# A change to a kernel

A Trainium2 kernel in raw Bass. Each change is traced through the code before it is run; then its result is given, and at the end why.

## The inputs

From the reference program:

~~~python
kernel_name = 'mk_flamingo_gated_d1_seqx_r4_4faa87'
~~~

The reference program's inputs, by name, type and shape:

~~~text
x: float32 [8, 512, 256]
ctx_1024: float32 [8, 512, 256]
g_xattn: float32 [1]
g_ffn: float32 [1]
L0_xattn_wq: float32 [256, 256]
L0_xattn_bq: float32 [256]
L0_xattn_wk: float32 [256, 256]
L0_xattn_bk: float32 [256]
L0_xattn_wv: float32 [256, 256]
L0_xattn_bv: float32 [256]
L0_xattn_wo: float32 [256, 256]
L0_xattn_bo: float32 [256]
L0_xattn_pos_bias: float32 [512, 512]
L0_xattn_gamma: float32 [256]
L0_xattn_beta: float32 [256]
L0_xattn_w1: float32 [256, 1024]
L0_xattn_b1: float32 [1024]
L0_xattn_w2: float32 [1024, 256]
L0_xattn_b2: float32 [256]
L0_ffn_W_r: float32 [256, 256]
L0_ffn_W_k: float32 [256, 256]
L0_ffn_W_v: float32 [256, 256]
L0_ffn_mu_r: float32 [256]
L0_ffn_mu_k: float32 [256]
~~~

## The kernel

This version passes the check below. Parts that the changes do not touch are left out, as marked.

~~~python
from contextlib import ExitStack
import concourse.bass as bass
from concourse import mybir
F32 = mybir.dt.float32
F32R = mybir.dt.float32r
ALU = mybir.AluOpType
ACT = mybir.ActivationFunctionType
AX_X = mybir.AxisListType.X
P = 128
BATCH = 8
T = 512
D = 256
# ... lines 13 to 15 left out
TT = T // P
DC = D // P
# ... lines 18 to 21 left out
WIN = 2 * P
FAR = 64 + TT
FIN_DVE = 3
FIRST_DVE = 2
NU = 8
# ... lines 27 to 30 left out
def window(j):
    return min(max(j * P - BAND, 0), T - WIN)
def flamingo_gated_block(nc, A_x, A_ctx, A_vec, A_rows, A_far, A_pos, A_wk, A_wq, A_wv, A_wo,
                         A_w1, A_w2, A_fk, A_fr, A_fv, out):
    ctx = ExitStack()
    with ctx:
        def sb(name, cols, dt=F32):
            return ctx.enter_context(nc.sbuf_tensor(name, [P, cols], dt))[:, :]
        def sem(name):
            return ctx.enter_context(nc.semaphore(name))
        ident = sb("ident", P)
# ... lines 42 to 54 left out
        w_hi = [sb(f"w_hi{u}", unit_cols[u], F32R) for u in range(NU)]
        w_lo = [sb(f"w_lo{u}", unit_cols[u], F32R) for u in range(NU)]
        ew_hi = sb("ew_hi", TT * WIN, F32R)
        ew_lo = sb("ew_lo", TT * WIN, F32R)
        tile_rows = sb("tile_rows", TT * FAR, F32R)
        far_c = sb("far_c", T, F32R)
        c_col = sb("c_col", TT)
        sums_r = [sb(f"sums_r{part}", D, F32R) for part in range(2)]
        ek_sums = sb("ek_sums", DC * TT)
        ek_rows = sb("ek_rows", DC * 96)
        pos_nmax = sb("pos_nmax", TT)
        emb = [sb(f"emb{p}", TT * D) for p in range(2)]
        norm = sb("norm", TT * D)
        emb_hi, emb_lo = sb("emb_hi", DC * T, F32R), sb("emb_lo", DC * T, F32R)
# ... lines 69 to 71 left out
        ek_hi, ek_lo = sb("ek_hi", TT * D, F32R), sb("ek_lo", TT * D, F32R)
        y_hi, y_lo = ek_hi, ek_lo
        ev_hi, ev_lo = sb("ev_hi", TT * D, F32R), sb("ev_lo", TT * D, F32R)
        sq_hi, sq_lo = ev_hi, ev_lo
        res = sb("res", TT * D)
# ... lines 77 to 83 left out
        x1 = sb("x1", TT * D)
        xn_t = sb("xn_t", DC * (T + 1))
        x_in = sb("x_in", TT * D)
        xk = sb("xk", DC * T)
        xk_hi, xk_lo = sb("xk_hi", DC * T, F32R), sb("xk_lo", DC * T, F32R)
        xr = sb("xr", DC * T)
        far_in = xr[:, 0:2 * TT * FAR]
        xr_hi, xr_lo = hid_hi[0], hid_lo[0]
        out_sb = sb("out_sb", TT * D)
        stage = [hid[0], hid[1], x1, out_sb]
        UNIT_STAGE = [0, 1, 0, 1, 2, 3, 2, 3]
# ... lines 95 to 103 left out
        ps = ctx.enter_context(nc.psum_tensor("ps", [P, 4 * PAIR], F32))
        def bank(pair, b=0, n=512):
            o = pair * PAIR + 512 * b
            return ps[:, o:o + n]
        def pair(k):
            return ps[:, k * PAIR:(k + 1) * PAIR]
        x_landed, ctx_landed, again_landed, out_stored = (sem("x_landed"), sem("ctx_landed"), sem("again_landed"),
                                                             sem("out_stored"))
        vec_landed, rows_landed, far_landed = sem("vec_landed"), sem("rows_landed"), sem("far_landed")
        tile_rows_done, c_col_done, far_masked, far_turned = (sem("tile_rows_done"), sem("c_col_done"),
                                                              sem("far_masked"), sem("far_turned"))
        far_hi_done, far_lo_done = sem("far_hi_done"), sem("far_lo_done")
        ek_summed, ek_rows_done = sem("ek_summed"), sem("ek_rows_done")
        sums_done, sums_hi_done, sums_lo_done = sem("sums_done"), sem("sums_hi_done"), sem("sums_lo_done")
# ... lines 118 to 124 stand in the diff
        mv_done = {k: sem(f"mv_{k}_done") for k in KINDS}
        ve_done = {k: sem(f"ve_{k}_done") for k in KINDS}
        rs_done = {k: sem(f"rs_{k}_done") for k in KINDS}
        nmr_done = {k: sem(f"nmr_{k}_done") for k in KINDS}
        norm_done = {k: sem(f"norm_{k}_done") for k in ("head", "mid", "fin")}
        emb_bo_done, ff_sum_done = sem("emb_bo_done"), sem("ff_sum_done")
        a_scaled_done, a_rows_done = sem("a_scaled_done"), sem("a_rows_done")
        emb_done, emb_turned, emb_hi_done, emb_lo_done = (sem("emb_done"), sem("emb_turned"), sem("emb_hi_done"),
                                                          sem("emb_lo_done"))
        k_done, kmax_done, kbias_done = sem("k_done"), sem("kmax_done"), sem("kbias_done")
        ek_done, v_done, q_done, val_done, exp_q_done = (sem("ek_done"), sem("v_done"), sem("q_done"), sem("val_done"),
                                                         sem("exp_q_done"))
        ek_turned, ek_hi_done, ek_lo_done = sem("ek_turned"), sem("ek_hi_done"), sem("ek_lo_done")
        ev_done, ev_hi_done, ev_lo_done = sem("ev_done"), sem("ev_hi_done"), sem("ev_lo_done")
        den_done, num_done, den_read, recip_done = sem("den_done"), sem("num_done"), sem("den_read"), sem("recip_done")
        y_done, y_hi_done, y_lo_done = sem("y_done"), sem("y_hi_done"), sem("y_lo_done")
        wo_half_done, fv_half_done = sem("wo_half_done"), sem("fv_half_done")
        res_half_done, emb_half_done = sem("res_half_done"), sem("emb_half_done")
        wo_done, res_done, mid_turned = sem("wo_done"), sem("res_done"), sem("mid_turned")
        a_hi_done, a_lo_done = sem("a_hi_done"), sem("a_lo_done")
        beta_w1_done, b1_done = sem("beta_w1_done"), sem("b1_done")
# ... lines 146 to 154 left out
        relu_k_done, sq_done, sq_hi_done, sq_lo_done, tanh_r_done = (sem("relu_k_done"), sem("sq_done"), sem("sq_hi_done"),
                                                                   sem("sq_lo_done"), sem("tanh_r_done"))
# ... lines 157 to 160 left out
        def most(count, top):
            return min(count, top) if isinstance(count, int) else count
        def has(n):
            return not isinstance(n, int) or 0 <= n < BATCH
        def f32(ap):
            return ap.bitcast(F32)
        def tile(ap, a, n=D):
            return ap[:, a * n:(a + 1) * n]
        def low(eng, dst, src, hi, ready, count, done):
            eng.wait_ge(ready, count)
            eng.tensor_tensor(dst, src, f32(hi), ALU.subtract).then_inc(done, 1)
# ... lines 172 to 175 left out
        def y_low(eng, n):
            low(eng, y_lo, y, y_hi, y_hi_done, n + 1, y_lo_done)
        def sq_low(eng, n):
            low(eng, sq_lo, xk, sq_hi, sq_hi_done, n + 1, sq_lo_done)
        def make_emb(eng, n, p):
            eng.wait_ge(ctx_landed, 16 * (n + 1))
            eng.wait_ge(norm_done["head"], TT * (n + 1))
            eng.tensor_tensor(emb[p], x_in, emb[p], ALU.add).then_inc(emb_done, 1)
        def is_last(n):
            return isinstance(n, int) and n == BATCH - 1
        def delta_buf(n):
            return x_beta if is_last(n) else out_sb
        def delta_of(eng, n, chunks=range(DC)):
# ... lines 189 to 192 left out
            for c in chunks:
                o = c * (T + 1)
                eng.wait_ge(xn_t_done, DC * n + c + 1)
                eng.tensor_tensor(tile(delta_buf(n), c, T), xn_t[:, o + 1:o + 1 + T], xn_t[:, o:o + T],
                                  ALU.subtract).then_inc(delta_done, 1)
        def key_pair(n):
            return 1 if is_last(n) else 0
        def xr_of(n):
            return gate_q if is_last(n) else xr
        def out_of(n):
            return xr_of(n) if is_last(n) else out_sb
# ... lines 204 to 213 stand in the diff
            return a.rearrange("b (a p) d -> p b a d", p=P)[:, bass.ds(n, 1)]
        W1_UNITS = (2, 3)
        SQUARES = {0: (A_wk, A_wq), 1: (A_wv, A_wo), 6: (A_fk, A_fr), 7: (A_fv,)}
        def load_unit(eng, u):
            dst = stage[UNIT_STAGE[u]]
# ... lines 219 to 231 left out
        def _(sp):
            def batch_dma(sb_tile, dram, n):
                return sb_tile.rearrange("p (b a d) -> p b a d", b=1, a=TT), rows_of(dram, n)
            def load_x(n):
                after(sp, emb_done, n)
                sp.dma_start(*batch_dma(x_in, A_x, n)).then_inc(x_landed, 16)
            def load_ctx(n, p):
                after(sp, res_done, n - 1)
                after(sp, emb_done, n)
                sp.dma_start(*batch_dma(emb[p], A_ctx, n)).then_inc(ctx_landed, 16)
            def load_again(n):
                after(sp, x1_done, TT * n)
                sp.dma_start(*batch_dma(x_beta, A_x, n)).then_inc(again_landed, 16)
            def store(n):
                sp.wait_ge(out_done, n + 1)
                sp.dma_start(rows_of(out, n), out_sb.rearrange("p (b a d) -> p b a d", b=1, a=TT)).then_inc(out_stored, 16)
            load_x(0)
# ... lines 249 to 275 stand in the diff
            load_again(BATCH - 1)
            store(BATCH - 2)
            for h in range(2):
                sp.wait_ge(out_done, BATCH + h)
                sp.dma_start(rows_of(out, BATCH - 1)[:, :, 2 * h:2 * h + 2],
                             tile(out_of(BATCH - 1), h, PAIR // 2).rearrange("p (b a d) -> p b a d", b=1, a=2)).then_inc(out_stored, 16)
            sp.wait_ge(out_stored, 16 * (BATCH + 1))
        @block.gpsimd
        def _(pool):
            def stats(kind, n):
# ... lines 286 to 304 left out
            def scale_a(n, p):
                pool.wait_ge(norm_done["mid"], TT * (n + 1))
                after(pool, out_done, n - 1)
                after(pool, ff_sum_done, DC * (n - 1))
                with_row(a_rows[p], norm, gamma_rows, ALU.mult, a_scaled_done)
# ... lines 310 to 315 stand in the diff
                add_row(emb[p], bo_rows, emb_bo_done)
            def x_plus_beta(n):
                pool.wait_ge(dve_const, 3)
                pool.wait_ge(again_landed, 16 * (n + 1))
                add_row(x_beta, beta_t, x_beta_done)
            def ev_low(n):
                low(pool, ev_lo, val, ev_hi, ev_hi_done, n + 1, ev_lo_done)
            pool.memset(ident, 0.0).then_inc(ident_set, 1)
# ... lines 324 to 330 left out
            stats("head", 0)
            for u in range(2):
                v = stage[2 + u].rearrange("p (a j) -> p a j", a=2)
                pool.wait_ge(pos_landed[u], 16)
                pool.affine_select(out=v, in_=v, compare_op=ALU.is_gt, fill=0.0, base=BAND + 2 * u * P,
                                   pattern=[[P, 2], [-1, T]], channel_multiplier=1).then_inc(pos_masked, 1)
# ... lines 337 to 375 stand in the diff
            x_plus_beta(b)
            xr_low(pool, a)
            stats("ff", b)
            pool.wait_ge(relu_k_done, a + 1)
            pool.tensor_tensor(xk, xk, xk, ALU.mult).then_inc(sq_done, 1)
            stats("fin", b)
        @block.vector
        def _(dve):
# ... lines 384 to 396 left out
            def head_stats(n):
                dve.wait_ge(x_landed, 16 * (n + 1))
                row_stats("head", n, x_in)
# ... lines 400 to 402 left out
            def key_max(n, src=1):
# ... lines 404 to 409 left out
                for c in range(DC):
                    bk = vec[:, C_BK + c:C_BK + c + 1]
                    dve.tensor_scalar(kbias[:, c:c + 1], neg_kmax[:, c:c + 1], bk, bk, ALU.subtract, ALU.add
                                      ).then_inc(kbias_done, 1)
            def pos_max(u):
                dve.wait_ge(pos_masked, 2 * u + 2)
                dve.tensor_reduce(pos_nmax[:, 2 * u:2 * u + 2], stage[2 + u].rearrange("p (a j) -> p a j", a=2), AX_X,
                                  ALU.max, negate=True).then_inc(pos_max_done, 1)
            def keep_values(n, src=1):
# ... lines 419 to 425 stand in the diff
                                  bv, ALU.add).then_inc(val_done, 1)
            def sum_keys(n):
                after(dve, ek_rows_done, n)
                for c in range(DC):
                    dve.wait_ge(ek_done, DC * n + c + 1)
# ... lines 431 to 434 left out
                dve.tensor_copy(ek_rows.rearrange("p (c k r) -> p c k r", c=DC, k=3)[:, :, :, 0:TT],
                                ek_sums.rearrange("p (c k j) -> p c k j", c=DC, k=1).to_broadcast([P, DC, 3, TT])
                                ).then_inc(ek_rows_done, 1)
            def keys_low(n):
                dve.wait_ge(ek_hi_done, n + 1)
                dve.tensor_tensor(ek_lo, pair(0), f32(ek_hi), ALU.subtract).then_inc(ek_lo_done, 1)
            def weigh_values(n):
                dve.wait_ge(val_done, n + 1)
                dve.tensor_tensor(val, pair(0), val, ALU.mult).then_inc(ev_done, 1)
            def unit_low(u):
                dve.wait_ge(w_hi_done, u + 1)
                n = unit_cols[u]
                raw, hi, lo = stage[UNIT_STAGE[u]][:, :n], f32(w_hi[u])[:, :n], w_lo[u][:, :n]
# ... lines 448 to 456 stand in the diff
                dve.tensor_tensor(r[64:FAR], bank(2, part, D)[64:FAR], f32(r)[64:FAR], ALU.subtract).then_inc(sums_lo_done, 1)
            def recip(n, c):
                dve.wait_ge(den_done, DC * n + c + 1)
                dve.wait_ge(exp_q_done, DC * n + c + 1)
                if c == 0:
                    dve.wait_ge(ek_turned, n + 1)
                dve.scalar_tensor_tensor(out=tile(y, c, T), in0=tile(gate_q, c, T), scalar=1.0, in1=bank(1, c),
                                         op0=ALU.add, op1=ALU.mult).then_inc(den_read, 1)
                dve.wait_ge(den_read, DC * n + c + 1)
                dve.reciprocal(tile(y, c, T), tile(y, c, T)).then_inc(recip_done, 1)
            def make_y(n):
                for c in range(DC):
                    dve.wait_ge(num_done, DC * n + c + 1)
                    dve.wait_ge(recip_done, DC * n + c + 1)
                    dve.tensor_tensor(tile(y, c, T), bank(2, c), tile(y, c, T), ALU.mult).then_inc(y_done, 1)
            def scale_ff(n):
# ... lines 473 to 478 left out
                    dve.scalar_tensor_tensor(out=tile(x1_of(n), a), in0=tile(res, a), scalar=mv["ff"][:, 2 * a:2 * a + 1],
                                             in1=gamma_t, op0=ALU.subtract, op1=ALU.mult).then_inc(scaled_done, 1)
# ... lines 481 to 485 left out
                    dve.scalar_tensor_tensor(out=tile(x1_of(n), a), in0=tile(x1_of(n), a), scalar=rs["ff"][:, a:a + 1],
                                             in1=tile(x_beta, a), op0=ALU.mult, op1=ALU.add).then_inc(x1_done, 1)
# ... lines 488 to 494 left out
            def ff_stats(n, between=None):
                dve.wait_ge(ff_sum_done, DC * (n + 1))
                row_stats("ff", n, res, between)
            def fin_stats(n):
                dve.wait_ge(x1_done, TT * (n + 1))
                row_stats("fin", n, x1_of(n))
# ... lines 501 to 505 left out
            def normalise_mid(n):
                after(dve, fin_turned, DC * (n - 1))
                dve.wait_ge(nmr_done["mid"], n + 1)
                normalise_tiles("mid", res, range(TT - FIRST_DVE, TT))
            def normalise_fin(n):
                dve.wait_ge(mid_turned, most(n + 2, BATCH))
                dve.wait_ge(a_scaled_done, most(n + 2, BATCH))
                dve.wait_ge(nmr_done["fin"], n + 1)
                normalise_tiles("fin", x1_of(n), range(FIN_DVE))
# ... lines 515 to 557 left out
                        dve.bn_stats(tile(st["mid"], a, HD), tile(res, a)).then_inc(st_done["mid"], 1)
# ... lines 559 to 561 left out
                    dve.bn_aggr(tile(mv["mid"], a, 2), tile(st["mid"], a, HD)).then_inc(mv_done["mid"], 1)
            def a_low(n):
                dve.wait_ge(a_hi_done, DC * (n + 1))
                dve.tensor_tensor(a_lo, pair(2), f32(a_hi), ALU.subtract).then_inc(a_lo_done, 1)
            def make_b1():
                dve.wait_ge(beta_w1_done, 1)
                dve.tensor_tensor(b1, bank(3, 0, HC), vec[:, C_B1:C_B1 + HC], ALU.add).then_inc(b1_done, 1)
                dve.wait_ge(b1_done, 1)
                dve.tensor_scalar(neg_b1, b1, -1.0, None, ALU.mult).then_inc(neg_b1_done, 1)
# ... lines 571 to 583 left out
            dve.wait_ge(nmr_done["head"], 1)
            normalise_tiles("head", x_in, range(TT - FIRST_DVE, TT))
            dve.wait_ge(ctx_landed, 16)
            dve.wait_ge(norm_done["head"], TT)
            for h in range(2):
                v = tile(emb[0], h, 2 * D)
                dve.tensor_tensor(v, tile(x_in, h, 2 * D), v, ALU.add
                                  ).then_inc(*((emb_half_done, 1) if h == 0 else (emb_done, 1)))
# ... lines 592 to 629 stand in the diff
                if has(a):
                    mix_k(a)
                if has(d):
                    emb_low(d)
# ... lines 634 to 698 stand in the diff
            a, b = BATCH - 2, BATCH - 1
            hidden_low(b, 2)
# ... lines 701 to 703 left out
            hidden_low(b, 3)
# ... lines 705 to 727 left out
        def _(act):
            def normalise_tile(kind, src, a):
                act.activation(tile(x_in if kind == "head" else norm, a), tile(src, a), ACT.Identity, bias=nmr[kind][:, a:a + 1],
                               scale=rs[kind][:, a:a + 1]).then_inc(norm_done[kind], 1)
# ... lines 732 to 751 left out
            def emb_high(n):
                act.wait_ge(emb_turned, n + 1)
                act.activation(emb_hi, pair(0), ACT.Copy).then_inc(emb_hi_done, 1)
            def exp_keys(n, src=1):
                act.wait_ge(kbias_done, DC * (n + 1))
                after(act, y_lo_done, n)
                for c in range(DC):
                    act.activation(tile(ek_t, c, T), bank(src, c), ACT.Exp, bias=kbias[:, c:c + 1]).then_inc(ek_done, 1)
# ... lines 760 to 765 left out
            def ek_high(n):
                act.wait_ge(ek_turned, n + 1)
                after(act, wo_done, n)
                act.activation(ek_hi, pair(0), ACT.Copy).then_inc(ek_hi_done, 1)
            def sums_high(n, part):
                act.wait_ge(sums_done, 2 * n + part + 1)
                if part == 0:
                    after(act, num_done, DC * n)
                act.activation(sums_r[part][0:FAR], bank(2, part, D)[0:FAR], ACT.Copy).then_inc(sums_hi_done, 1)
            def ev_high(n):
                act.wait_ge(ev_done, n + 1)
                after(act, fv_done, n - 2)
                act.activation(ev_hi, val, ACT.Copy).then_inc(ev_hi_done, 1)
# ... lines 779 to 798 left out
            def square_high(n):
                act.wait_ge(sq_done, n + 1)
                act.wait_ge(num_done, most(DC * (n + 3), DC * BATCH))
                act.activation(sq_hi, xk, ACT.Copy).then_inc(sq_hi_done, 1)
            def y_high(n):
                act.wait_ge(y_done, DC * (n + 1))
                act.activation(y_hi, y, ACT.Copy).then_inc(y_hi_done, 1)
            def a_high(n):
                after(act, w1_done, NQ * n)
                act.wait_ge(mid_turned, n + 1)
                for c in range(DC):
# ... lines 810 to 816 stand in the diff
                for b in range(2):
                    m = 2 * q + b
                    act.activation(tile(hid_hi[q % 2], b, T), bank(HP[q], b), ACT.Relu,
# ... lines 820 to 833 left out
            act.wait_ge(nmr_done["head"], 1)
            for a in range(TT - FIRST_DVE):
                normalise_tile("head", x_in, a)
            unit_high(0)
            emb_high(0)
            act.wait_ge(vec_landed, 16)
# ... lines 840 to 918 stand in the diff
                    ev_high(d)
            run_steps(act, step)
            a, b = BATCH - 2, BATCH - 1
            hidden_high(b, 2)
# ... lines 923 to 938 left out
        def _(pe):
            def mm(o, s, m, start, stop):
                return pe.matmul(o, s, m, start=start, stop=stop, skip_group_check=True)
# ... lines 942 to 954 left out
            def unit(u, k):
                return w_hi[u][:, 512 * k:512 * (k + 1)], w_lo[u][:, 512 * k:512 * (k + 1)]
# ... lines 957 to 1001 left out
            def turn_emb(n, p):
                pe.wait_ge(emb_done, n + 1)
                after(pe, ev_done, n)
                turn(0, emb[p], emb_turned)
            def keys(n, dst=1):
                pe.wait_ge(emb_hi_done, n + 1)
                if dst == 1:
                    after(pe, den_read, DC * n)
                channels_out(dst, unit(0, 0), emb_hi, emb_lo, emb_lo_done, n + 1, k_done)
# ... lines 1011 to 1017 left out
            def values(n, dst=1):
                if dst == 1:
                    pe.wait_ge(exp_q_done, DC * (n + 1))
                rows_out(dst, unit(1, 0), emb_hi, emb_lo, emb_lo_done, n + 1, v_done)
            def turn_keys(n):
                pe.wait_ge(emb_lo_done, n + 1)
                relus_read(NQ * (n - 1) + 1)
                turn_back(0, ek_t, ek_turned)
            def near(dst, c, part, ew, first=False):
                for j in range(TT):
                    o = bank(dst, c)[:, window(j):window(j) + WIN]
                    for w in ew:
# ... lines 1030 to 1043 stand in the diff
                    after(pe, xn_t_done, DC * (n - 1))
                    relus_read(NQ * (n - 1) + 2)
                    pe.wait_ge(ek_rows_done, n + 1)
                    for c in range(DC):
                        last = pe.transpose(bank(2, 0)[0:FAR, c * P:(c + 1) * P], ek_rows[:, 96 * c:96 * c + FAR], ident)
                else:
                    o = bank(2, 1, D)[0:FAR]
                    for p in (hi, lo):
                        if p is lo:
                            pe.wait_ge(lo_ready, n + 1)
                        for j in range(TT):
                            last = mm(o, tile(tile_rows, j, FAR), tile(p, j), p is hi and j == 0, p is lo and j == TT - 1)
                last.then_inc(sums_done, 1)
                if part == 1:
                    near(dst, 0, lo, (ew_hi,))
# ... lines 1059 to 1073 stand in the diff
                for m in range(HC):
                    for k in range(DC):
                        last = mm(bank(3, 0)[:, m:m + 1], stage[UNIT_STAGE[W1_UNITS[k]]][:, m * P:(m + 1) * P],
                                  vec[:, C_BETA + k:C_BETA + k + 1], m == 0 and k == 0, m == HC - 1 and k == DC - 1)
                last.then_inc(beta_w1_done, 1)
            def hidden(n, q, hi_count=None):
# ... lines 1080 to 1087 left out
                for b in range(2):
                    m = 2 * q + b
                    for k in range(DC):
                        last = mm(bank(HP[q], b), w_hi[2 + k][:, m * P:(m + 1) * P], tile(a_lo, k, T), False, k == DC - 1)
                last.then_inc(w1_done, 1)
            def add_hidden(n, q):
# ... lines 1094 to 1110 left out
                for a in range(TT):
                    last = add(hi_only, hid_lo[r], a, True)
# ... lines 1113 to 1115 left out
            def turn_fin(n):
                pe.wait_ge(norm_done["fin"], TT * (n + 1))
                relus_read(most(NQ * (n + 1) + 2, NQ * BATCH))
                turn(2, norm, fin_turned, by_chunk=True)
            def ffn_k(n):
                pe.wait_ge(emb_lo_done, most(n + 4, BATCH))
                channels_out(key_pair(n), unit(6, 0), xk_hi, xk_lo, xk_lo_done, n + 1, fk_done, xk_hi_done, DC * n)
            def ffn_r(n):
                pe.wait_ge(y_done, most(DC * (n + 3), DC * BATCH))
                pe.wait_ge(xn_t_done, DC * (n + 1))
                pe.wait_ge(xr_hi_done, n + 1)
                rows_out(2, unit(6, 1), xr_hi, xr_lo, xr_lo_done, n + 1, fr_done)
            def ffn_v(n, between=None):
# ... lines 1129 to 1135 stand in the diff
                for c in range(DC):
                    for a in range(2 * h, 2 * h + 2):
# ... lines 1138 to 1233 stand in the diff
            pe.wait_ge(den_read, DC * BATCH)
            hidden(b, 3)
            add_hidden(b, 2)
            add_hidden(b, 3)
# ... lines 1238 to 1240 left out
            pe.wait_ge(sq_done, a + 1)
            pe.wait_ge(tanh_r_done, a + 1)
            ffn_v(a, lambda: turn_fin(b))
            pe.wait_ge(hid_lo_done, 2 * NQ * BATCH)
# ... lines 1245 to 1283 left out
~~~

## The check

Each version is built for the chip and then run in the instruction-level simulator with its race detector on. The run must end, and the outputs must be finite and agree with the reference within bounds. A version can fail by a data race, a semaphore race, a deadlock, NaN or inf, wrong values, a read of memory that it has not written, or a refusal by the build. The simulator fills memory that was never written with NaN and refuses most reads of bytes that still belong to an earlier tile.

## Change 1, to the kernel above

~~~diff
--- before.py
+++ after.py
@@ -118,7 +118,9 @@
         unit_landed = [sem(f"unit_landed{u}") for u in range(NU)]
         pos_landed = [sem(f"pos_landed{u}") for u in range(2)]
         ident_set, const_set, dve_const, act_const = sem("ident_set"), sem("const_set"), sem("dve_const"), sem("act_const")
-        w_hi_done, w_lo_done = sem("w_hi_done"), sem("w_lo_done")
+        w_hi_done = sem("w_hi_done")
+        w_lo_done = [sem(f"w_lo_done{u}") for u in range(NU)]
+        emb_raw_done = sem("emb_raw_done")
         pos_masked, pos_max_done, pos_exp_done = sem("pos_masked"), sem("pos_max_done"), sem("pos_exp_done")
         pos_turned, ew_hi_done, ew_lo_done = sem("pos_turned"), sem("ew_hi_done"), sem("ew_lo_done")
         st_done = {k: sem(f"st_{k}_done") for k in KINDS}
@@ -204,10 +206,10 @@
         def x1_of(n):
             return emb[BATCH % 2] if is_last(n) else x1
         def run_steps(eng, step):
-            for n in range(BATCH):
+            for n in range(1, BATCH):
                 step(n, n % 2)
         def ew_window(j):
-            return bank(2 + j // 2, j % 2)[:, window(j):window(j) + WIN]
+            return pair(2)[:, j * WIN:(j + 1) * WIN]
         HP = [0, 2, 0, 1]
         block = ctx.enter_context(nc.Block())
         def rows_of(a, n):
@@ -249,27 +251,28 @@
             load_ctx(0, 0)
             load_unit(sp, 0)
             sp.dma_start(vec, A_vec).then_inc(vec_landed, 16)
+            load_x(1)
+            load_ctx(1, 1)
             sp.dma_start(far_in, A_far).then_inc(far_landed, 16)
             for k, row in ((4, bv_rows), (2, bo_rows), (0, gamma_t), (0, gamma_rows), (1, beta_t), (3, bias_rows)):
                 sp.dma_start(row, A_rows[:, k * D:(k + 1) * D]).then_inc(rows_landed, 16)
-            load_x(1)
-            load_ctx(1, 1)
             for u in (2, 3):
-                sp.wait_ge(w_lo_done, u - 1)
+                sp.wait_ge(w_lo_done[u - 2], 1)
                 load_unit(sp, u)
             sp.wait_ge(pos_turned, 2)
             load_unit(sp, 4)
             load_unit(sp, 5)
+            load_x(2)
+            load_ctx(2, 0)
+            for u in (6, 7):
+                sp.wait_ge(w_lo_done[u - 2], 1)
+                load_unit(sp, u)
             def step(i, p):
                 if has(i - 1):
                     load_again(i - 1)
                 if has(i + 2):
                     load_x(i + 2)
                     load_ctx(i + 2, p)
-                if isinstance(i, int) and i == 0:
-                    for u in (6, 7):
-                        sp.wait_ge(w_lo_done, u - 1)
-                        load_unit(sp, u)
                 if has(i - 2):
                     store(i - 2)
             run_steps(sp, step)
@@ -310,6 +313,9 @@
             def finish_a(n, p):
                 pool.wait_ge(a_scaled_done, n + 1)
                 add_row(a_rows[p], bias_rows, a_rows_done)
+            def unit_low(u):
+                pool.wait_ge(w_hi_done, u + 1)
+                pool.tensor_tensor(w_lo[u], stage[UNIT_STAGE[u]], f32(w_hi[u]), ALU.subtract).then_inc(w_lo_done[u], 1)
             def emb_plus_bo(n, p):
                 pool.wait_ge(emb_turned, n + 1)
                 pool.wait_ge(rows_landed, 16 * 6)
@@ -337,39 +343,43 @@
                 pool.wait_ge(pos_masked, 2 * u + 1)
                 pool.affine_select(out=v, in_=v, compare_op=ALU.is_gt, fill=0.0, base=BAND - 2 * u * P,
                                    pattern=[[-P, 2], [1, T]], channel_multiplier=-1).then_inc(pos_masked, 1)
+            stats("head", 1)
             emb_plus_bo(0, 0)
-            stats("head", 1)
             make_emb(pool, 1, 1)
+            ev_low(0)
+            low(pool, emb_lo, xk, emb_hi, emb_raw_done, 1, emb_lo_done)
+            unit_low(4)
+            emb_plus_bo(1, 1)
+            unit_low(5)
+            stats("mid", 0)
+            scale_a(0, 0)
+            stats("head", 2)
+            make_emb(pool, 2, 0)
+            pool.wait_ge(dve_const, 4)
             def step(i, p):
                 a, b, d, e = i - 2, i - 1, i + 1, i + 2
                 ev_low(i)
                 if has(a):
                     delta_of(pool, a)
-                if has(a):
                     xk_low(pool, a)
                     xr_low(pool, a)
                 if has(d):
                     emb_plus_bo(d, 1 - p)
-                if i > 0:
-                    y_low(pool, i)
-                    if has(e):
-                        stats("head", e)
+                y_low(pool, i)
+                if has(e):
+                    stats("head", e)
                 if has(a):
                     sq_low(pool, a)
-                if has(b):
-                    finish_a(b, 1 - p)
-                    x_plus_beta(b)
+                finish_a(b, 1 - p)
+                x_plus_beta(b)
                 stats("mid", i)
                 scale_a(i, p)
                 if is_last(i):
                     finish_a(i, p)
                 if has(e):
-                    if i == 0:
-                        stats("head", e)
                     make_emb(pool, e, p)
-                if has(b):
-                    stats("ff", b)
-                    stats("fin", b)
+                stats("ff", b)
+                stats("fin", b)
             run_steps(pool, step)
             a, b = BATCH - 2, BATCH - 1
             pool.wait_ge(norm_done["fin"], TT * BATCH - TT)
@@ -419,7 +429,7 @@
                 dve.wait_ge(v_done, n + 1)
                 after(dve, scaled_done, TT * (n - 1))
                 after(dve, norm_done["mid"], TT * n)
-                if isinstance(n, int) and n == 0:
+                if n == 0:
                     dve.wait_ge(rows_landed, 16 * 6)
                 bv = bv_rows.rearrange("p (o d) -> p o d", o=1).to_broadcast([P, TT, D])
                 dve.tensor_tensor(val.rearrange("p (a d) -> p a d", a=TT), pair(src).rearrange("p (a d) -> p a d", a=TT),
@@ -448,9 +458,9 @@
                 if u in W1_UNITS:
                     k = u - W1_UNITS[0]
                     dve.scalar_tensor_tensor(out=lo, in0=raw, scalar=vec[:, C_GAMMA + k:C_GAMMA + k + 1], in1=hi,
-                                             op0=ALU.mult, op1=ALU.subtract).then_inc(w_lo_done, 1)
+                                             op0=ALU.mult, op1=ALU.subtract).then_inc(w_lo_done[u], 1)
                 else:
-                    dve.tensor_tensor(lo, raw, hi, ALU.subtract).then_inc(w_lo_done, 1)
+                    dve.tensor_tensor(lo, raw, hi, ALU.subtract).then_inc(w_lo_done[u], 1)
             def sums_low(n, part):
                 dve.wait_ge(sums_hi_done, 2 * n + part + 1)
                 r = sums_r[part]
@@ -592,38 +602,50 @@
             unit_low(0)
             pos_max(0)
             emb_low(0)
-            unit_low(1)
+            pos_max(1)
             head_stats(1)
             key_max(0)
-            pos_max(1)
+            unit_low(1)
             dve.wait_ge(const_set, 3)
             sum_keys(0)
-            dve.wait_ge(far_landed, 16)
-            dve.wait_ge(c_col_done, 2)
-            for a in range(TT):
-                v = tile(far_in, TT + a, FAR)
-                dve.tensor_scalar(v, v, c_col[:, a:a + 1], None, ALU.mult).then_inc(far_masked, 1)
+            for j in range(TT):
+                dve.wait_ge(ew_hi_done, j + 1)
+                dve.tensor_tensor(tile(ew_lo, j, WIN), ew_window(j), f32(tile(ew_hi, j, WIN)), ALU.subtract
+                                  ).then_inc(ew_lo_done, 1)
+            keys_low(0)
+            dve.wait_ge(far_hi_done, 1)
+            dve.tensor_tensor(far_c[32:64], bank(1, 1)[32:64], f32(far_c)[32:64], ALU.subtract).then_inc(far_lo_done, 1)
             keep_values(0, 3)
+            sums_low(0, 0)
+            weigh_values(0)
+            recip(0, 0)
+            sums_low(0, 1)
+            recip(0, 1)
+            make_y(0)
+            make_b1()
+            y_low(dve, 0)
+            unit_low(2)
+            first_attention_sum()
+            key_max(1)
+            normalise_mid(0)
+            unit_low(3)
+            a_low(0)
+            head_stats(2)
+            sum_keys(1)
+            hidden_low(0, 0)
             dve.wait_ge(act_const, 3)
-            dve.wait_ge(rows_landed, 16 * 6)
             dve.tensor_tensor(bias_rows, bias_rows, beta_t, ALU.add).then_inc(dve_const, 1)
             dve.tensor_scalar(gamma_t, gamma_t, gates[:, 0:1], None, ALU.mult).then_inc(dve_const, 1)
             dve.wait_ge(dve_const, 2)
             dve.tensor_scalar(beta_t, beta_t, gates[:, 0:1], None, ALU.mult).then_inc(dve_const, 1)
             dve.tensor_scalar(gates[:, 1:2], gates[:, 2:3], 0.5, None, ALU.mult).then_inc(dve_const, 1)
-            for j in range(TT):
-                if j == TT // 2:
-                    keys_low(0)
-                dve.wait_ge(ew_hi_done, j + 1)
-                dve.tensor_tensor(tile(ew_lo, j, WIN), ew_window(j), f32(tile(ew_hi, j, WIN)), ALU.subtract
-                                  ).then_inc(ew_lo_done, 1)
-            dve.wait_ge(far_hi_done, 1)
-            dve.tensor_tensor(far_c[32:64], bank(1, 1)[32:64], f32(far_c)[32:64], ALU.subtract).then_inc(far_lo_done, 1)
-            weigh_values(0)
+            hidden_low(0, 1)
+            keep_values(1)
+            keys_low(1)
+            weigh_values(1)
             dve.wait_ge(dve_const, 4)
             def step(i, p):
                 a, b, d, e = i - 2, i - 1, i + 1, i + 2
-                first = isinstance(i, int) and i == 0
                 sums_low(i, 0)
                 recip(i, 0)
                 sums_low(i, 1)
@@ -634,65 +656,36 @@
                 recip(i, 1)
                 if has(a):
                     mix_r(a)
-                if first:
-                    make_b1()
                 make_y(i)
-                if first:
-                    unit_low(2)
-                    y_low(dve, i)
                 if has(a):
                     square(a)
-                if has(d) and not first:
+                if has(d):
                     key_max(d)
-                if isinstance(i, int) and i == 1:
+                if i == 1:
                     unit_low(6)
                     unit_low(7)
-                if has(e) and not first:
+                if has(e):
                     head_stats(e)
-                if has(b):
-                    hidden_low(b, 2)
-                if has(d) and not first:
+                hidden_low(b, 2)
+                if has(d):
                     sum_keys(d)
-                if first:
-                    first_attention_sum()
-                else:
-                    attention_sum(i, p)
-                if first:
-                    key_max(d, 3)
-                    normalise_mid(i)
-                    unit_low(3)
-                if has(b):
-                    hidden_low(b, 3)
+                attention_sum(i, p)
+                hidden_low(b, 3)
                 if has(a):
                     gate_ffn(a)
-                if not first:
-                    normalise_mid(i)
+                normalise_mid(i)
                 if has(a):
                     make_out(a)
-                if has(b):
-                    ff_sum(b, 1 - p)
-                if first:
-                    head_stats(e)
-                if has(b):
-                    ff_stats(b, lambda: a_low(i))
-                else:
-                    a_low(i)
-                if first:
-                    unit_low(4)
-                    unit_low(5)
-                if has(b):
-                    scale_ff(b)
-                    finish_x1(b)
-                    fin_stats(b)
+                ff_sum(b, 1 - p)
+                ff_stats(b, lambda: a_low(i))
+                scale_ff(b)
+                finish_x1(b)
+                fin_stats(b)
                 hidden_low(i, 0)
-                if first:
-                    sum_keys(d)
                 hidden_low(i, 1)
-                if has(b):
-                    normalise_fin(b)
+                normalise_fin(b)
                 if has(d):
                     keep_values(d)
-                if has(d):
                     keys_low(d)
                     weigh_values(d)
             run_steps(dve, step)
@@ -810,7 +803,7 @@
                     act.activation(tile(a_hi, c, T), bank(2, c), ACT.Copy).then_inc(a_hi_done, 1)
             def hidden_high(n, q):
                 j = NQ * n + q
-                if isinstance(n, int) and j == 0:
+                if j == 0:
                     act.wait_ge(neg_b1_done, 1)
                 act.wait_ge(w1_done, j + 1)
                 after(act, w2_done, j - 1)
@@ -840,79 +833,85 @@
             act.activation(neg_bq, vec[:, C_BQ:C_BQ + DC], ACT.Copy, scale=-1.0).then_inc(act_const, 1)
             act.activation(gates[:, 0:1], vec[:, C_GX:C_GX + 1], ACT.Tanh).then_inc(act_const, 1)
             act.activation(gates[:, 2:3], vec[:, C_GF:C_GF + 1], ACT.Tanh).then_inc(act_const, 1)
-            unit_high(1)
-            act.wait_ge(far_landed, 16)
-            act.activation(tile_rows, far_in[:, 0:TT * FAR], ACT.Copy).then_inc(tile_rows_done, 1)
             for u in range(2):
                 act.wait_ge(pos_max_done, u + 1)
                 for a in range(2):
                     v = tile(stage[2 + u], a, T)
                     act.activation(v, v, ACT.Exp, bias=pos_nmax[:, 2 * u + a:2 * u + a + 1]).then_inc(pos_exp_done, 1)
                 if u == 0:
-                    unit_high(2)
-                    exp_keys(0)
+                    unit_high(1)
             act.wait_ge(c_col_done, 1)
             act.activation(c_col, pos_nmax, ACT.Exp).then_inc(c_col_done, 1)
+            exp_keys(0)
             act.wait_ge(act_const, 1)
-            exp_q(0, 2)
-            ek_high(0)
+            exp_q(0, 3)
+            act.wait_ge(far_landed, 16)
+            act.wait_ge(c_col_done, 2)
+            for a in range(TT):
+                v = tile(far_in, TT + a, FAR)
+                act.activation(v, v, ACT.Identity, scale=c_col[:, a:a + 1]).then_inc(far_masked, 1)
             for j in range(TT):
                 act.wait_ge(pos_turned, j // 2 + 1)
                 act.activation(tile(ew_hi, j, WIN), ew_window(j), ACT.Copy).then_inc(ew_hi_done, 1)
+            ek_high(0)
             act.wait_ge(far_turned, 1)
             act.activation(far_c[0:FAR], bank(1, 1)[0:FAR], ACT.Copy).then_inc(far_hi_done, 1)
             normalise("head", 1, x_in)
             sums_high(0, 0)
+            act.activation(tile_rows, far_in[:, 0:TT * FAR], ACT.Copy).then_inc(tile_rows_done, 1)
             ev_high(0)
+            act.wait_ge(v_done, 1)
+            emb_high(1)
+            act.activation(xk, pair(0), ACT.Copy).then_inc(emb_raw_done, 1)
+            sums_high(0, 1)
+            unit_high(2)
             unit_high(3)
+            unit_high(4)
+            unit_high(5)
+            y_high(0)
+            normalise("mid", 0, res)
+            exp_keys(1)
+            a_high(0)
+            exp_q(1, 3)
+            normalise("head", 2, x_in)
+            hidden_high(0, 0)
+            hidden_high(0, 1)
+            ek_high(1)
+            sums_high(1, 0)
+            ev_high(1)
             def step(i, p):
                 a, b, d, e = i - 2, i - 1, i + 1, i + 2
-                first = isinstance(i, int) and i == 0
-                if first:
-                    unit_high(4)
                 if has(d):
                     after(act, v_done, d)
                     emb_high(d)
                 sums_high(i, 1)
-                if isinstance(i, int) and i == 1:
+                if i == 1:
                     unit_high(6)
                     unit_high(7)
                 if has(a):
                     mixed_high(a)
-                if first:
-                    unit_high(5)
-                if has(a):
                     mixed_r_high(a)
                     relu_k(a)
                 y_high(i)
                 if has(a):
                     square_high(a)
                     tanh_r(a)
-                if first:
-                    exp_q(d)
-                if has(d) and not first:
+                if has(d):
                     exp_keys(d)
-                if has(b):
-                    hidden_high(b, 2)
-                if has(e) and not first:
+                hidden_high(b, 2)
+                if has(e):
                     normalise("head", e, x_in)
-                if has(b):
-                    hidden_high(b, 3)
+                hidden_high(b, 3)
                 normalise("mid", i, res)
-                if first:
-                    exp_keys(d, 3)
                 a_high(i)
-                if has(e) and first:
-                    normalise("head", e, x_in)
-                if has(d) and not first:
+                if has(d):
                     exp_q(d)
                 hidden_high(i, 0)
                 hidden_high(i, 1)
-                if has(b):
-                    normalise("fin", b, x1)
+                normalise("fin", b, x1)
                 if has(d):
                     ek_high(d)
-                if has(b) and not is_last(i):
+                if not is_last(i):
                     turned_copy(b)
                 if has(d):
                     sums_high(d, 0)
@@ -1030,14 +1029,7 @@
                         mm(o, part[:, D * j + c * P:D * j + (c + 1) * P], tile(w, j, WIN),
                            first and j == 0 and w is ew[0], False)
             def weigh(n, part, dst, hi, lo, lo_ready, done, between=None):
-                opening = isinstance(n, int) and n == 0 and part == 0
-                if opening:
-                    pe.wait_ge(ew_hi_done, TT)
-                    near(dst, 0, hi, (ew_hi,), True)
-                    pe.wait_ge(ew_lo_done, TT)
-                    near(dst, 0, hi, (ew_lo,))
-                else:
-                    near(dst, 0, hi, (ew_hi, ew_lo), True)
+                near(dst, 0, hi, (ew_hi, ew_lo), True)
                 if part == 0:
                     pe.wait_ge(lo_ready, n + 1)
                     near(dst, 0, lo, (ew_hi,))
@@ -1059,15 +1051,27 @@
                     if between is not None:
                         between()
                     pe.wait_ge(sums_lo_done, 2 * n + 2)
-                if opening:
-                    pe.wait_ge(tile_rows_done, 1)
-                    pe.wait_ge(far_lo_done, 1)
                 near(dst, 1, hi, (ew_hi, ew_lo), True)
                 near(dst, 1, lo, (ew_hi,))
                 pe.wait_ge(sums_hi_done, 2 * n + part + 1)
                 pe.wait_ge(sums_lo_done, 2 * n + part + 1)
                 for c in range(DC):
                     mm(bank(dst, c), sums_r[part][0:FAR, c * P:(c + 1) * P], far_c[0:FAR], False, True).then_inc(done, 1)
+            def weigh_first():
+                pe.wait_ge(ew_lo_done, TT)
+                pe.wait_ge(ek_rows_done, 1)
+                for c in range(DC):
+                    last = pe.transpose(bank(2, 0)[0:FAR, c * P:(c + 1) * P], ek_rows[:, 96 * c:96 * c + FAR], ident)
+                last.then_inc(sums_done, 1)
+                pe.wait_ge(ek_hi_done, 1)
+                for c in range(DC):
+                    near(1, c, ek_hi, (ew_hi, ew_lo), True)
+                    pe.wait_ge(ek_lo_done, 1)
+                    if c == 0:
+                        pe.wait_ge(far_lo_done, 1)
+                    near(1, c, ek_lo, (ew_hi,))
+                    pe.wait_ge(sums_lo_done, 1)
+                    mm(bank(1, c), sums_r[0][0:FAR, c * P:(c + 1) * P], far_c[0:FAR], False, True).then_inc(den_done, 1)
             def fold_beta():
                 for k in range(DC):
                     pe.wait_ge(unit_landed[W1_UNITS[k]], unit_count(W1_UNITS[k]))
@@ -1129,7 +1133,7 @@
                 pe.wait_ge(sq_hi_done, n + 1)
                 relus_read(most(NQ * (n + 1) + 3, NQ * BATCH))
                 rows_out(0, unit(7, 0), sq_hi, sq_lo, sq_lo_done, n + 1, fv_done,
-                         fv_half_done if isinstance(n, int) and n >= BATCH - 2 else None, between)
+                         fv_half_done if n >= BATCH - 2 else None, between)
             pe.wait_ge(ident_set, 2)
             for h in range(2):
                 pe.wait_ge(*((emb_half_done, 1) if h == 0 else (emb_done, 1)))
@@ -1138,96 +1142,109 @@
                         last = pe.transpose(bank(0, c)[:, a * P:(a + 1) * P],
                                             emb[0][:, D * a + c * P:D * a + (c + 1) * P], ident)
             last.then_inc(emb_turned, 1)
-            pe.wait_ge(w_lo_done, 1)
+            pe.wait_ge(w_lo_done[0], 1)
             keys(0)
-            queries(0, 2)
-            pe.wait_ge(w_lo_done, 2)
-            values(0, 3)
+            queries(0, 3)
+            pe.wait_ge(pos_exp_done, TT)
+            for j in range(TT):
+                w = window(j)
+                for a in range(TT):
+                    lo, hi = max(a * P, w), min((a + 1) * P, w + WIN)
+                    if lo < hi:
+                        r = lo - a * P
+                        src = stage[2 + a // 2][:, T * (a % 2) + j * P:T * (a % 2) + (j + 1) * P]
+                        o = ew_window(j)[:, lo - w:hi - w]
+                        if hi - lo == P:
+                            last = pe.transpose(o, src, ident)
+                        else:
+                            last = mm(o, src, ident[:, r:r + hi - lo], True, True)
+                if j % 2 == 1:
+                    last.then_inc(pos_turned, 1)
             pe.wait_ge(ek_done, DC)
             turn_keys(0)
-            pe.wait_ge(pos_exp_done, TT)
-            for u in range(2):
-                pe.wait_ge(*((exp_q_done, DC) if u == 0 else (val_done, 1)))
-                for b in range(2):
-                    for a in range(TT):
-                        j = 2 * u + b
-                        last = pe.transpose(bank(2 + u, b)[:, a * P:(a + 1) * P],
-                                            stage[2 + a // 2][:, T * (a % 2) + j * P:T * (a % 2) + (j + 1) * P], ident)
-                last.then_inc(pos_turned, 1)
             pe.wait_ge(far_masked, TT)
             for a in range(TT):
                 last = pe.transpose(bank(1, 1)[0:FAR, a * P:(a + 1) * P], tile(far_in, TT + a, FAR), ident)
             last.then_inc(far_turned, 1)
+            pe.wait_ge(exp_q_done, DC)
+            pe.wait_ge(w_lo_done[1], 1)
+            values(0, 3)
+            weigh_first()
+            turn_emb(1, 1)
+            pe.wait_ge(ev_hi_done, 1)
+            pe.wait_ge(sums_lo_done, 1)
+            pe.wait_ge(tile_rows_done, 1)
+            weigh(0, 1, 2, ev_hi, ev_lo, ev_lo_done, num_done)
+            pe.wait_ge(val_done, 1)
+            fold_beta()
+            pe.wait_ge(y_hi_done, 1)
+            rows_out(2, unit(1, 1), y_hi, y_lo, y_lo_done, 1, wo_done, wo_half_done)
+            keys(1)
+            pe.wait_ge(b1_done, 1)
+            queries(1, 3)
+            pe.wait_ge(norm_done["mid"], TT)
+            turn(2, norm, mid_turned)
+            for u in W1_UNITS:
+                pe.wait_ge(w_lo_done[u], 1)
+            pe.wait_ge(emb_lo_done, 2)
+            hidden(0, 0, 0)
+            hidden(0, 1)
+            pe.wait_ge(ek_done, DC * 2)
+            values(1)
+            turn_keys(1)
+            pe.wait_ge(w_lo_done[4], 1)
+            add_hidden(0, 0)
+            pe.wait_ge(w_lo_done[5], 1)
             def step(i, p):
                 a, b, d = i - 2, i - 1, i + 1
-                first = isinstance(i, int) and i == 0
                 pe.wait_ge(ek_hi_done, i + 1)
                 pe.wait_ge(val_done, i + 1)
                 weigh(i, 0, 1, ek_hi, ek_lo, ek_lo_done, den_done)
-                if first:
-                    fold_beta()
                 if has(d):
                     turn_emb(d, 1 - p)
                 pe.wait_ge(ev_hi_done, i + 1)
                 pe.wait_ge(sums_lo_done, 2 * i + 1)
-                weigh(i, 1, 2, ev_hi, ev_lo, ev_lo_done, num_done, (lambda: add_hidden(b, 1)) if has(b) else None)
+                weigh(i, 1, 2, ev_hi, ev_lo, ev_lo_done, num_done, lambda: add_hidden(b, 1))
                 if has(a):
-                    if isinstance(a, int) and a == 0:
-                        pe.wait_ge(w_lo_done, NU)
+                    if a == 0:
+                        for u in (6, 7):
+                            pe.wait_ge(w_lo_done[u], 1)
                     ffn_k(a)
-                if first:
-                    pe.wait_ge(b1_done, 1)
-                    keys(d, 3)
-                    queries(d, keys_in=3)
-                elif has(d):
+                if has(d):
                     keys(d)
                 if has(a):
                     ffn_r(a)
-                if has(b):
-                    if has(a):
-                        pe.wait_ge(sq_done, a + 1)
-                    pe.wait_ge(emb_lo_done, most(b + 3, BATCH))
-                    hidden(b, 2)
+                    pe.wait_ge(sq_done, a + 1)
+                pe.wait_ge(emb_lo_done, most(b + 3, BATCH))
+                hidden(b, 2)
                 if has(a):
                     pe.wait_ge(tanh_r_done, a + 1)
                 pe.wait_ge(y_hi_done, i + 1)
-                rows_out(2, unit(1, 1), y_hi, y_lo, y_lo_done, i + 1, wo_done, wo_half_done if first else None)
-                if has(b):
-                    pe.wait_ge(ek_done, most(DC * (b + 3), DC * BATCH))
-                    pe.wait_ge(den_read, most(DC * (b + 2), DC * BATCH))
-                    hidden(b, 3)
+                rows_out(2, unit(1, 1), y_hi, y_lo, y_lo_done, i + 1, wo_done)
+                pe.wait_ge(ek_done, most(DC * (b + 3), DC * BATCH))
+                pe.wait_ge(den_read, most(DC * (b + 2), DC * BATCH))
+                hidden(b, 3)
                 if has(a):
                     ffn_v(a)
-                if has(b):
-                    add_hidden(b, 2)
-                    add_hidden(b, 3)
-                if first:
-                    values(d)
+                add_hidden(b, 2)
+                add_hidden(b, 3)
                 pe.wait_ge(norm_done["mid"], TT * (i + 1))
                 turn(2, norm, mid_turned)
-                if has(d) and not first:
+                if has(d):
                     queries(d)
                 if has(a):
                     pe.wait_ge(gated_done, a + 1)
                 relus_read(NQ * i - 1)
-                if first:
-                    pe.wait_ge(w_lo_done, 4)
-                    pe.wait_ge(emb_lo_done, 2)
                 hidden(i, 0, DC * i)
                 hidden(i, 1)
                 if has(d):
-                    if not first:
-                        values(d)
+                    values(d)
                     turn_keys(d)
-                if first:
-                    pe.wait_ge(w_lo_done, 5)
-                    pe.wait_ge(ek_done, DC * 2)
                 add_hidden(i, 0)
                 if is_last(i):
                     relus_read(NQ * i + 1)
                     hidden(i, 2)
-                if has(b):
-                    turn_fin(b)
+                turn_fin(b)
             run_steps(pe, step)
             a, b = BATCH - 2, BATCH - 1
             add_hidden(b, 1)
~~~

### Trace

1. The diff in order.
- Semaphores: `w_lo_done` becomes one per unit; `emb_raw_done` is new.
- `run_steps` starts at 1, and the old step 0 becomes straight-line code on every queue.
- `ew_window(j)` moves from `bank(2 + j // 2, j % 2)` to `pair(2)[:, j*WIN:(j+1)*WIN]`.
- SP: `load_x(1)` goes earlier; batch 2 and units 6, 7 load before the loop.
- Pool: gains `unit_low(4)`, `unit_low(5)` and the low part of emb 1 from `xk`.
- DVE: opening reordered; far mask removed; constants later.
- ACT: far mask by Identity with scale `c_col`, a raw copy of `pair(0)` into `xk`, units 2 to 5 in a row.
- PE: queries 0 in pair 3, windowed position transposes, `weigh_first`, straight-line batch 0.

2. SP. Units 2 and 3 enter stages 0 and 1 after `w_lo_done[0]` and `[1]`. Units 4 and 5 enter stages 2 and 3 after `pos_turned` 2. `load_ctx(2, 0)` needs `res_done` 1 and `emb_done` 2. Could units 4 or 5 be stuck behind that? No, they are issued first. Units 6 and 7 wait for `w_lo_done[4]` and `[5]`, which Pool raises after `w_hi_done` 5 and 6. ACT produces those before `y_high(0)`, with no need of batch 2. No cycle forms.

3. Pool's `unit_low`. It writes `w_lo[u]` from the 1024-column `x1` and `out_sb`, all SBUF, which is legal for GpSimd. PE waits for `w_lo_done[4]` before `add_hidden(0, 0)` and for `[5]` before the loop. Each semaphore has one incrementer, so no wait can be met by another unit's low half.

4. Emb 1. ACT waits for `v_done` 1, runs `emb_high(1)`, then copies `pair(0)` to `xk` and raises `emb_raw_done`. Pool subtracts from that and makes `emb_lo_done` 2. Are old readers of `emb_lo` finished? `values(0, 3)` is the last, after keys and queries, and `v_done` closes it. Can PE overwrite `pair(0)` under the copy? `turn_keys(1)` waits for `emb_lo_done` 2, and so does the printed wait before `hidden(0, 0, 0)`. `xk` is next written for batch 0's feed-forward in step 2, downstream of that wait. DVE's first increment precedes the end of `keys(0)`, which waits for it, so the counts are ordered.

5. Position windows. The code now transposes only overlaps. For a cut of `a*P..` by window start w, `mm(o, src, ident[:, r:r+hi-lo])` gives `o[m, n] = src[r+n, m]`, the wanted transpose. The overlaps of four a-blocks tile each 256-column window fully, so no column is left unwritten. `start=True` clears bits, not data, so earlier windows in the bank survive. PE finishes j = 0, 1 in bank(2,0) before `pos_turned` 1, then writes bank(2,1), so ACT reads a bank PE has left.

6. ACT against DVE on those windows. ACT copies j = 0, raises `ew_hi_done` 1, then copies j = 1. DVE's `ew_lo` for j = 0 waits for count 1 only. Windows 0 and 1 now share bank(2,0) on all partitions; 2 and 3 share bank(2,1). Before, each j had its own bank. DVE's read of window 0 can therefore overlap ACT's read of window 1. The Trainium skill's PSUM page says read against read by two engines on one bank and quadrant raises `PSUM_COLLISION`. No semaphore orders them. It is not a conflict over bytes: both are reads, at disjoint columns. Whether the simulator's detector counts two reads is not settled by the printed text; this suspicion stays open.

7. Far rows. ACT waits for `far_landed` and `c_col_done` 2, scales in place, and raises `far_masked` 4 times; PE waits for `TT`. The plain half of `far_in` is copied later into `tile_rows`, and PE waits for `tile_rows_done` before `weigh(0, 1, ...)`. The first increment of `c_col_done` is in omitted lines, and its wait is unchanged.

8. `weigh_first`. `ew_lo_done` 4 frees pair 2 before the sum transposes. bank(1,0) is free since `ek_done`. bank(1,1) is read for `far_c`, and `far_lo_done` is waited in c = 0, before any c = 1 write. `sums_lo_done` 1 comes from DVE after `keep_values(0, 3)`, whose `values(0, 3)` was issued earlier. No cycle.

9. PE and DVE through batch 0. `turn_emb(1, 1)` needs `ev_done` 1: DVE gives it after `sums_low(0, 0)`. `weigh(0, 1)` needs `ev_lo_done` 1: Pool gives it after `make_emb(1, 1)`, which needs ACT's `normalise("head", 1)`, before `sums_high(0, 0)`. `fold_beta` writes bank(3,0) after `val_done` 1. `make_b1` precedes `y_low(dve, 0)`, matching PE's fold then `rows_out`. `queries(1, 3)` waits for `b1_done`. `keys(1)` has `den_read` 2.

10. Tail of the opening. `hidden(0, 1)` uses pair 2 after the mid turn. `values(1)` waits for `exp_q_done` 4, which also frees pair 3 for `add_hidden(0, 0)`, and `ek_done` 4 frees pair 1. ACT reaches these through `exp_keys(1)`, `a_high(0)` and `exp_q(1, 3)`. `normalise("head", 2)` needs Pool's stats after `scale_a(0, 0)`, whose norm tiles ACT gives before `exp_keys(1)` and DVE before `unit_low(3)`. DVE's `head_stats(2)` needs `load_x(2)`, gated by `emb_done` 2. Everything proceeds.

11. Constants. `bias_rows` takes unscaled `beta_t`, which is scaled after `dve_const` 2. The removed `rows_landed` wait on DVE is covered by `keep_values(0, 3)`. Pool's wait for `dve_const` 4 precedes `finish_a(0)`. The body of `first_attention_sum` is omitted; the gates' printed uses are all later.

12. Steps 1 to 7. With i ≥ 1, b = i − 1 always exists, so the dropped `has(b)` tests change nothing. In step 1, a = −1 still skips. Step 7 keeps its `has(d)` guards. `y_low` on Pool continues the count from DVE's 1.

13. Forecast: the dependencies close, with the raw emb copy covered by `emb_lo_done` 2. The riskiest new access is the paired reading of one bank in step 6. Its bytes are ordered by `ew_hi_done`, but the bank sharing is not, so a strict detector would report it. A pass is more likely than that report, with real doubt.

Verdict before the run: it passes the check (chance of passing: 66 in 100).

### Result

The version failed with a data race.

~~~text
PsumBankConflict: PSUM bank conflict (core 0): DVE READ(ps) and the earlier Activation READ(ps) both use PSUM bank 4, partitions 0-31, and nothing orders them: the earlier instruction is Activation instruction #28 and engine DVE is only synchronized with Activation instructions through #27.
Prior Instruction I-2148 : ACT Activation wait:S[pos_turned]>=1 out=[dt.float32r@ew_hi_set+256:[[1024, 128], [1, 256]]] in=[dt.float32@ps_set+2304:[[4096, 128], [1, 256]], 0, 1, 0] func=ActivationFunctionType.Copy  update:S[ew_hi_done]++1
Current Instruction I-722 : DVE TensorTensor wait:S[ew_hi_done]>=1 out=[dt.float32r@ew_lo_set:[[1024, 128], [1, 256]]] in=[dt.float32@ps_set+2048:[[4096, 128], [1, 256]], dt.float32@ew_hi_set:[[1024, 128], [1, 256]]] op=AluOpType.subtract  update:S[ew_lo_done]++1
~~~

## Trying a fix

Step 6 found it: `ps_set+2304` is ACT's window 1, `ps_set+2048` DVE's window 0, both in bank 4, and `ew_hi_done` 1 covers #27, not #28. Each DVE read must wait for its pair's second copy: count 2, then 4, which mends windows 2 and 3 too.

~~~diff
--- before.py
+++ after.py
@@ -610,5 +610,5 @@
             sum_keys(0)
             for j in range(TT):
-                dve.wait_ge(ew_hi_done, j + 1)
+                dve.wait_ge(ew_hi_done, 2 * (j // 2) + 2)
                 dve.tensor_tensor(tile(ew_lo, j, WIN), ew_window(j), f32(tile(ew_hi, j, WIN)), ALU.subtract
                                   ).then_inc(ew_lo_done, 1)
~~~

With counts 2, 2, 4, 4, ACT has finished both reads of a bank before DVE enters it; ACT's next reads are in the other bank. ACT reaches count 4 through `pos_turned` 2, which PE raises without any `ew_lo`, so no cycle forms. The remaining risk is a second fault in the reordered opening, hidden by this early stop, perhaps resting on left-out lines. Chance of passing: 82 in 100.

The patched version passed the check.

The run confirms that no bank conflict, race or deadlock remains in the check; the patched version was not run on a chip. The patch cures the fault: counts 2, 2, 4, 4 keep DVE out of a bank until ACT's second read there is finished. It gives up only DVE's read of a pair's first window beside ACT's copy of the second, and keeps the packed windows.

## Why change 1 failed

The rule comes from the PSUM page of the Trainium skill: two engines on one bank and quadrant at once collide, reads against reads and disjoint columns included. Before the change each window had a bank of its own, so `j + 1` was enough.

On a chip the fault shows only when the two reads overlap in time; this kernel was not run on one.

The trace in hindsight. Step 6 found the exact pair, banks and missing order, and cited the page that makes read against read a collision. It then left the matter open with "Whether the simulator's detector counts two reads is not settled by the printed text", and step 13 forecast a pass while repeating that the bank sharing is not ordered. The check's text does not name bank conflicts, but with the page's rule and no semaphore between the two reads there was reason enough to forecast a failure by a race.

Step 5 is right that ACT reads a bank PE has left, but that covers PE against ACT only. In step 8, "`ew_lo_done` 4 frees pair 2" is sound for the later transposes and orders nothing between ACT's and DVE's window reads.

To carry over. When a change packs PSUM regions that had a bank each into a shared bank, recheck every per-region wait between two engines, reads against reads included. Each access of one engine must be ordered, before or after, against every access of the other to the same bank and quadrant, not only to the same region. Here that takes a count that covers ACT's second read of the bank.
